# A change to a kernel

A Trainium2 kernel in Tile for eight cores. Each change is traced through the code before it is run; then its result is given, and at the end why.

## The inputs

From the reference program:

~~~python
kernel_name = 'mk_xattn_ffn_d1_seqx_r4_78718a'
~~~

The reference program's inputs, by name, type and shape, before any split over the cores:

~~~text
x: bfloat16 [4, 512, 512]
ctx_512: bfloat16 [4, 512, 128]
L0_xattn_W0: bfloat16 [8, 128, 64]
L0_xattn_a_self0: bfloat16 [8, 64]
L0_xattn_a_neigh0: bfloat16 [8, 64]
L0_xattn_b0: bfloat16 [8, 64]
L0_xattn_W1: bfloat16 [8, 512, 64]
L0_xattn_a_self1: bfloat16 [8, 64]
L0_xattn_a_neigh1: bfloat16 [8, 64]
L0_xattn_b1: bfloat16 [8, 64]
L0_ffn_gate_w: bfloat16 [64, 512]
L0_ffn_gate_up_proj: bfloat16 [64, 512, 384]
L0_ffn_down_proj: bfloat16 [64, 192, 512]
L0_ffn_shared_gate_w: bfloat16 [384, 512]
L0_ffn_shared_up_w: bfloat16 [384, 512]
L0_ffn_shared_down_w: bfloat16 [512, 384]
~~~

## The kernel

This version passes the check below.

~~~python
import ml_dtypes
import numpy as np
import concourse.bass as bass
import concourse.tile as tile
from concourse import mybir
from concourse.libnrt import PhysicalAddress, get_dma_mask_from_physical
from concourse.kernels.custom_comms.operand import DstId, remote_transfer
from concourse.kernels.custom_comms.mesh import (
    tile_mesh_reducescatter_device,
    tile_mesh_allgather_device,
)
from concourse.kernels.custom_comms.subchip_allgather import plan
BF, F32, U32 = mybir.dt.bfloat16, mybir.dt.float32, mybir.dt.uint32
ACT, ALU, AX = mybir.ActivationFunctionType, mybir.AluOpType, mybir.AxisListType
GROUPS = [list(range(8))]
P = 128
HI = 8 * 65
FT = HI + 8 * 64
XW = FT + 16
def input_shard_spec():
    all8 = ("core_a", "core_b", "hbm")
    ab = ("core_a", "core_b")
    return {
        "x": (ab, "hbm", None),
        "ctx_512": (ab, None, None),
        "L0_ffn_gate_up_proj": (all8, None, None),
        "L0_ffn_down_proj": (all8, None, None),
    }
def _consts():
    c = np.zeros((P, 8 + 1 + 128 + 1), np.float32)
    k = np.arange(P)
    e, ch = k // 16, k % 16
    c[:, 0:8] = e[:, None] == np.arange(8)[None, :]
    c[:, 8] = ch * 128 - 4096
    c[:, 9:137] = np.arange(128)[None, :]
    c[:, 137] = k
    b = np.zeros((P, 2, P), ml_dtypes.bfloat16)
    b[:, 0] = np.eye(P)
    b[:, 1] = (e[:, None] == e[None, :]) & (ch[:, None] < ch[None, :])
    s = np.zeros((16, 8, P), ml_dtypes.bfloat16)
    for h in range(8):
        s[h, h] = s[8 + h, h] = 1
    return c, b, s
def kernel(tc: tile.TileContext, ins: dict, outs: list) -> None:
    nc = tc.nc
    x, ctx = ins["x"], ins["ctx_512"]
    out = outs[0]
    W = {k[3:]: v for k, v in ins.items() if k.startswith("L0_")}
    xg = nc.dram_tensor("xg_all", [2048, 512], BF, kind="Internal")
    rt = nc.dram_tensor("rt_all", [8, 2048], F32, kind="Internal")
    partial = nc.dram_tensor("partial_sum", [2048 + P, 512], BF, kind="Internal")
    ctab, cbf, csel = (nc.inline_tensor(v, name=n) for v, n in zip(_consts(), ("ctab", "cbf", "csel")))
    with (
        tc.sbuf_pool(name="const", bufs=1) as cp,
        tc.sbuf_pool(name="work", bufs=2) as wp,
        tc.sbuf_pool(name="att", bufs=3) as ap_,
        tc.psum_pool(name="ps", bufs=1) as pp,
    ):
        half = nc.sync.partition_id() % 2
        own_off = nc.sync.snap(half * 256)
        par_off = nc.sync.snap(256 - half * 256)
        def psum(name, tag="mm", shape=(P, 512), dt=F32):
            bufs = {"mm": 1, "mg": 1}.get(tag, 2)
            return pp.tile(list(shape), dt, name=name, tag=tag, bufs=bufs)
        bc = {}
        w0 = cp.tile([P, 8, 64], BF, name="w0")
        nc.scalar.dma_start(out=w0[:], in_=W["xattn_W0"].rearrange("h f o -> f h o"))
        def load_bc(q, n):
            t = cp.tile([P, 512], BF, name="bc_" + n)
            q.dma_start(out=t[:], in_=W["xattn_" + n].rearrange("h o -> (h o)").partition_broadcast(P))
            bc[n] = t
        def load_row(q, n):
            t = cp.tile([1, 512], BF, name="row_" + n)
            q.dma_start(out=t[:], in_=W["xattn_" + n].rearrange("h o -> (h o)").unsqueeze(0))
            bc[n] = t
        cbt = cp.tile([P, 2, P], BF, name="cbt")
        idb, ltb = cbt[:, 0], cbt[:, 1]
        load_bc(nc.scalar, "a_neigh0")
        nc.gpsimd.dma_start(out=cbt[:], in_=cbf[:])
        load_bc(nc.scalar, "a_self0")
        ctxr = cp.tile([P, 2, 2, 128], BF, name="ctxr")
        nc.sync.dma_start(
            out=ctxr[:, 0], in_=ctx[0, bass.ds(own_off, 256), :].rearrange("(p j) f -> p j f", j=2))
        nc.sync.dma_start(
            out=ctxr[:, 1], in_=ctx[0, bass.ds(par_off, 256), :].rearrange("(p j) f -> p j f", j=2))
        xm = cp.tile([P, 2, 2, 256], BF, name="xm")
        xv = x[0].rearrange("(p j) f -> p j f", j=2)
        nc.sync.dma_start(out=xm[:, :, 0], in_=xv[:, :, bass.ds(own_off, 256)])
        nc.sync.dma_start(out=xm[:, :, 1], in_=xv[:, :, bass.ds(par_off, 256)])
        load_row(nc.sync, "b0")
        load_bc(nc.gpsimd, "a_neigh1")
        load_bc(nc.gpsimd, "a_self1")
        xc = cp.tile([P, 2, 512], BF, name="xc")
        nc.sync.dma_start(out=xc[:], in_=xv)
        w1 = cp.tile([P, 4, 8, 64], BF, name="w1")
        for c in range(4):
            nc.sync.dma_start(
                out=w1[:, c], in_=W["xattn_W1"][:, c * P:(c + 1) * P, :].rearrange("h p o -> p h o"))
        load_row(nc.sync, "b1")
        sel = cp.tile([16, 8, P], BF, name="sel")
        nc.sync.dma_start(out=sel[:], in_=csel[:])
        ct = cp.tile([P, 138], F32, name="ct")
        nc.sync.dma_start(out=ct[:], in_=ctab[:])
        gw = cp.tile([64, 512], BF, name="gw")
        nc.sync.dma_start(out=gw[:], in_=W["ffn_gate_w"][:, :])
        sgu = cp.tile([P, 2, 3, 512], BF, name="sgu")
        nc.sync.dma_start(out=sgu[:, 0], in_=W["ffn_shared_gate_w"].rearrange("(c p) f -> p c f", p=P))
        nc.sync.dma_start(out=sgu[:, 1], in_=W["ffn_shared_up_w"].rearrange("(c p) f -> p c f", p=P))
        sd = cp.tile([P, 4, 384], BF, name="sd")
        nc.sync.dma_start(out=sd[:], in_=W["ffn_shared_down_w"].rearrange("(c p) f -> p c f", p=P))
        zt = cp.tile([P, 512], BF, name="zt")
        nc.gpsimd.memset(zt[:], 0.0)
        nc.sync.dma_start(out=partial[:, :].rearrange("(p r) f -> p r f", p=P),
                          in_=zt[:].unsqueeze(1).to_broadcast([P, 17, 512]))
        wgu = cp.tile([P, 8, 4, 384], BF, name="wgu")
        wdn = cp.tile([96, 8, 2, 512], BF, name="wdn")
        for e in range(0, 8, 2):
            nc.sync.dma_start(
                out=wgu[:, e:e + 2],
                in_=W["ffn_gate_up_proj"][e:e + 2].rearrange("e (c p) f -> p e c f", p=P))
        for e in range(0, 8, 4):
            nc.sync.dma_start(
                out=wdn[:, e:e + 4],
                in_=W["ffn_down_proj"][e:e + 4].rearrange("e (c p) f -> p e c f", p=96))
        mhalf = cp.tile([P, 2], F32, name="mhalf")
        nc.gpsimd.memset(mhalf[:], -0.5)
        onesr = cp.tile([1, P], BF, name="onesr")
        nc.gpsimd.memset(onesr[:], 1.0)
        f0 = cp.tile([P, 4, FT], BF, name="f0", tag="f0gx")
        xo = cp.tile([P, 2, XW], BF, name="xo")
        xp = cp.tile([P, 2, XW], BF, name="xp")
        nc.gpsimd.memset(f0[:, :, 0:HI].rearrange("p c (h w) -> p c h w", h=8)[:, :, :, 64:65], 1.0)
        nc.gpsimd.memset(xo[:, :, 0:HI].rearrange("p c (h w) -> p c h w", h=8)[:, :, :, 64:65], 1.0)
        def rstd(out, var):
            ve = wp.tile([P, 1], F32, name="ve")
            nc.vector.tensor_scalar(out=ve[:], in0=var, scalar1=1e-5, scalar2=None, op0=ALU.add)
            nc.gpsimd.tensor_tensor(out=out, in0=ve[:], in1=mhalf[:, 0:1], op=ALU.pow)
        def transposes(dst, srcs, eng=None):
            pt = psum("pt", "pt", (P, 4, P), BF)
            m = srcs[0].shape[0]
            for i, s in enumerate(srcs):
                nc.tensor.transpose(pt[:, i, 0:m], s, idb[0:m, 0:m])
            src = pt[:, 0:len(srcs), 0:m]
            if len(dst.shape) == 4:
                src = src.rearrange("p (c q) m -> p c q m", c=dst.shape[1])
            (eng or nc.vector).tensor_copy(out=dst, in_=src)
        def wa_of(wa, wt, c, i, n, eng):
            tmp = wp.tile([P, 8, 64], F32, name="watmp")
            eng.tensor_tensor(out=tmp[:], in0=wt, in1=bc[n][:].rearrange("p (h o) -> p h o", h=8), op=ALU.mult)
            with nc.allow_low_precision("scores"):
                nc.vector.tensor_reduce(out=wa[:, c, i * 8:i * 8 + 8], in_=tmp[:], axis=AX.X, op=ALU.add)
        wa0 = cp.tile([P, 1, 16], BF, name="wa0")
        wa_of(wa0, w0[:], 0, 1, "a_neigh0", nc.vector)
        wa_of(wa0, w0[:], 0, 0, "a_self0", nc.vector)
        ctxT = cp.tile([P, 4, P], BF, name="ctxT")
        transposes(ctxT[:], [ctxr[:, c // 2, c % 2] for c in range(4)])
        ctxTn = ctxT[:].rearrange("f (a j) m -> f a m j", a=2)
        sn0 = cp.tile([P, 2, 8], F32, name="sn0")
        ps = psum("s0", "mm", (P, 128))
        for j in range(2):
            nc.tensor.matmul(ps[:, 8 * j:8 * j + 8], ctxT[:, j], wa0[:, 0, 0:8], start=True, stop=True)
        nc.vector.tensor_scalar(out=sn0[:].rearrange("p j h -> p (j h)"), in0=ps[:, 0:16], scalar1=-0.8,
                                scalar2=None, op0=ALU.mult)
        M = cp.tile([P, 2, 512], F32, name="M")
        M3 = cp.tile([P, 2, 3, 512], BF, name="M3")
        for j in range(2):
            xmj = xm[:, j].rearrange("p a m -> p (a m)")
            st = wp.tile([P, 6], F32, name="bnst")
            nc.vector.bn_stats(out=st[:], in_=xmj)
            mv = wp.tile([P, 2], F32, name="mv")
            nc.vector.bn_aggr(out=mv[:], in_=st[:])
            rs = wp.tile([P, 1], F32, name="rs")
            rstd(rs[:], mv[:, 1:2])
            nc.vector.tensor_scalar(out=M[:, j], in0=xmj, scalar1=mv[:, 0:1], scalar2=rs[:],
                                    op0=ALU.subtract, op1=ALU.mult)
            nc.vector.tensor_scalar(out=M[:, j], in0=M[:, j], scalar1=1.0, scalar2=1e10,
                                    op0=ALU.subtract, op1=ALU.mult)
        def split_M(j):
            t = wp.tile([P, 512], F32, name="mt")
            nc.scalar.copy(out=M3[:, j, 0], in_=M[:, j])
            nc.vector.tensor_tensor(out=t[:], in0=M[:, j], in1=M3[:, j, 0], op=ALU.subtract)
            nc.scalar.copy(out=M3[:, j, 1], in_=t[:])
            nc.vector.tensor_tensor(out=M3[:, j, 2], in0=t[:], in1=M3[:, j, 1], op=ALU.subtract)
        def split_feat(dst, mms, bias):
            ps = psum("feat")
            for i, (l, r) in enumerate(mms):
                nc.tensor.matmul(ps[:], l, r, start=(i == 0), stop=False)
            nc.tensor.matmul(ps[:], onesr[:], bias, start=False, stop=True)
            pv = ps[:].rearrange("p (h o) -> p h o", h=8)
            hi = dst[:, 0:HI].rearrange("p (h w) -> p h w", h=8)[:, :, 0:64]
            lo = dst[:, HI:FT].rearrange("p (h w) -> p h w", h=8)
            nc.scalar.copy(out=hi, in_=pv)
            nc.vector.tensor_tensor(out=lo, in0=pv, in1=hi, op=ALU.subtract)
        ON_POOL = (0, 2, 4, 6)
        G = cp.tile([P, 4, 512], F32, name="G", tag="big")
        def head_scores(g_mm, sn, j, h):
            r = ap_.tile([P, 512], F32, name="r")
            if h in ON_POOL:
                gh = G[:, ON_POOL.index(h)]
                if j == 0:
                    gb = psum("gb", "gb")
                    g_mm(gb, h, True)
                    nc.vector.tensor_copy(out=gh, in_=gb[:])
                nc.scalar.activation(out=r[:], in_=gh, func=ACT.Relu, bias=sn[:, j, h:h + 1], scale=-0.8)
                mg = ap_.tile([P, 512], F32, name="mgs", bufs=2)
                nc.gpsimd.tensor_tensor(out=mg[:], in0=M[:, j], in1=gh, op=ALU.add)
            else:
                gb = psum("gb", "gb")
                g_mm(gb, h, True)
                nc.scalar.activation(out=r[:], in_=gb[:], func=ACT.Relu, bias=sn[:, j, h:h + 1], scale=-0.8)
                mg = psum("mg", "mg")
                for k in range(3):
                    nc.tensor.matmul(mg[:], idb, M3[:, j, k], start=(k == 0), stop=False)
                g_mm(mg, h, False)
            ne = ap_.tile([P, 512], F32, name="ne", bufs=2)
            nm = ap_.tile([P, 1], F32, name="nm")
            nc.vector.tensor_tensor_reduce(out=ne[:], in0=r[:], in1=mg[:], scale=-1.0, scalar=3.0e38,
                                           op0=ALU.add, op1=ALU.min, accum_out=nm[:])
            return ne, nm
        def attention(g_mm, sn, feats, j, post):
            for hh in range(2):
                o = psum("o", "o", (P, 4, 65))
                for h4 in range(4):
                    h = hh * 4 + h4
                    ne, nm = head_scores(g_mm, sn, j, h)
                    pr = ap_.tile([P, 512], BF, name="pr")
                    nc.scalar.activation(out=pr[:], in_=ne[:], func=ACT.Exp, bias=nm[:], scale=-1.0)
                    prv = pr[:].rearrange("p (a m j) -> p a j m", a=2, j=2)
                    prT = ap_.tile([P, 4, P], BF, name="prT")
                    transposes(prT[:], [prv[:, c // 2, c % 2] for c in range(4)])
                    for c in range(4):
                        f = feats[c]
                        nc.tensor.matmul(o[:, h4, 0:65], prT[:, c], f[:, h * 65:h * 65 + 65],
                                         start=(c == 0), stop=False)
                        nc.tensor.matmul(o[:, h4, 0:64], prT[:, c], f[:, HI + h * 64:HI + h * 64 + 64],
                                         start=False, stop=(c == 3))
                ri = wp.tile([P, 4, 1], F32, name="ri")
                nc.vector.reciprocal(out=ri[:], in_=o[:, :, 64:65])
                t = wp.tile([P, 4, 64], F32, name="elt")
                nc.vector.tensor_tensor(out=t[:], in0=o[:, :, 0:64], in1=ri[:].to_broadcast([P, 4, 64]),
                                        op=ALU.mult)
                ex = wp.tile([P, 4, 64], F32, name="elx")
                nc.scalar.activation(out=ex[:], in_=t[:], func=ACT.Exp)
                nc.vector.tensor_scalar(out=ex[:], in0=ex[:], scalar1=1.0, scalar2=1.0, op0=ALU.min,
                                        op1=ALU.subtract)
                hv = wp.tile([P, 256], F32, name="hv")
                nc.vector.scalar_tensor_tensor(
                    out=hv[:], in0=t[:].rearrange("p h o -> p (h o)"), scalar=0.0,
                    in1=ex[:].rearrange("p h o -> p (h o)"), op0=ALU.max, op1=ALU.add)
                post(j, hh, hv)
        def g_mm0(ps, h, first):
            nc.tensor.matmul(ps[:].rearrange("p (a m j) -> p a m j", a=2, j=2),
                             wa0[:, 0, 8 + h:9 + h].to_broadcast([P, P]), ctxTn, start=first, stop=True)
        for c in range(4):
            split_feat(f0[:, c],
                       [(ctxT[:, c], w0[:].rearrange("p h o -> p (h o)"))], bc["b0"][:])
        split_M(0)
        wa1 = cp.tile([P, 4, 16], BF, name="wa1")
        hT = cp.tile([P, 4, 2, 2, P], BF, name="hT", tag="hlT")
        sn1 = cp.tile([P, 2, 8], F32, name="sn1")
        def split_T(dT, src, hl, j, hh):
            cols = slice(hh * 256, hh * 256 + 256)
            nc.scalar.copy(out=hl[:, 0, cols], in_=src)
            nc.vector.tensor_tensor(out=hl[:, 1, cols], in0=src, in1=hl[:, 0, cols], op=ALU.subtract)
            transposes(dT[:, 2 * hh:2 * hh + 2, :, j], [hl[:, q, (2 * hh + c) * P:(2 * hh + c + 1) * P] for c in range(2) for q in range(2)])
        hls = {}
        def post0(j, hh, hv):
            if hh == 0:
                hls[j] = wp.tile([P, 2, 512], BF, name="hl")
            split_T(hT, hv[:], hls[j], j, hh)
            if hh == 0:
                if j == 0:
                    for c in range(4):
                        wa_of(wa1, w1[:, c], c, 0, "a_self1", nc.gpsimd)
                        wa_of(wa1, w1[:, c], c, 1, "a_neigh1", nc.gpsimd)
                return
            split_feat(xo[:, j, 0:FT],
                       [(hT[:, c, q, j], w1[:, c].rearrange("p h o -> p (h o)"))
                        for c in (2, 3, 0, 1) for q in range(2)], bc["b1"][:])
            pg = psum("pg", "mm", (P, 128))
            for c in range(4):
                nc.tensor.matmul(pg[:, 0:16], hT[:, c, 0, j], wa1[:, c], start=(c == 0), stop=(c == 3))
            nc.vector.tensor_scalar(out=sn1[:, j], in0=pg[:, 0:8], scalar1=-0.8, scalar2=None, op0=ALU.mult)
            nc.vector.tensor_copy(out=xo[:, j, FT:FT + 8], in_=pg[:, 8:16])
            nc.vector.tensor_tensor(out=xo[:, j, FT + 8:FT + 16], in0=pg[:, 8:16],
                                    in1=xo[:, j, FT:FT + 8], op=ALU.subtract)
        f0s = [f0[:, c] for c in range(4)]
        attention(g_mm0, sn0, f0s, 0, post0)
        split_M(1)
        attention(g_mm0, sn0, f0s, 1, post0)
        gwT = cp.tile([P, 4, 64], BF, name="gwT")
        transposes(gwT[:], [gw[:, c * P:(c + 1) * P] for c in range(4)], nc.any)
        sguT = cp.tile([P, 2, 3, 4, P], BF, name="sguT")
        for g in range(2):
            for s in range(3):
                transposes(sguT[:, g, s], [sgu[:, g, s, c * P:(c + 1) * P] for c in range(4)], nc.any)
        sdT = cp.tile([P, 3, 4, P], BF, name="sdT")
        for s in range(3):
            transposes(sdT[:, s], [sd[:, c, s * P:(s + 1) * P] for c in range(4)], nc.any)
        with tc.collective(replica_groups=GROUPS, shared_outs=[xp[:]], sems=2) as cc:
            passed = cc.remote_sem_update_broadcast(cc.sems[1]).ins
            for arm in tc.SwitchCoreId([mybir.EngineType.Pool], n=128):
                mine = plan(2, 0)[arm.pa.phys]
                dst = [w.dst for w in mine.writes if w.dst != arm.pa.phys][0]
                pa = PhysicalAddress.from_phys(dst)
                cc.remote_dma_fused([remote_transfer(
                    dst_ids=[DstId(rid=pa.rid, pnc=pa.pnc)],
                    dma_engine_mask=get_dma_mask_from_physical(arm.pa.phys, dst),
                    remote_sem=cc.sems[0].sem, src=xo[:], dst=xp[:])])
            n_eng = bin(get_dma_mask_from_physical(0, [w.dst for w in plan(2, 0)[0].writes if w.dst != 0][0])).count("1")
            cc.wait_inc(cc.sems[0], n_eng, acquire=[xp[:]])
            cc.wait_inc(cc.sems[1], passed.remote_sem_inc(), acquire=[xp[:]])
        f1 = [xo[:, 0], xo[:, 1], xp[:, 0], xp[:, 1]]
        g1 = cp.tile([16, 2, P, 2], BF, name="g1")
        for a in range(2):
            pt = psum("pt", "pt", (P, 4, P), BF)
            for j in range(2):
                nc.tensor.transpose(pt[0:16, j], f1[2 * a + j][:, FT:FT + 16], idb)
            nc.vector.tensor_copy(out=g1[:, a].rearrange("k m j -> k j m"), in_=pt[0:16, 0:2])
        def g_mm1(ps, h, first):
            nc.tensor.matmul(ps[:], sel[:, h], g1[:].rearrange("k a m j -> k (a m j)"), start=first, stop=True)
        x2 = cp.tile([P, 2, 512], F32, name="x2")
        xnb = cp.tile([P, 2, 512], BF, name="xnb")
        xnT = cp.tile([P, 4, 2, 2, P], BF, name="xnT", tag="hlT")
        st1 = cp.tile([P, 2, 2, 6], F32, name="st1")
        vT = cp.tile([64, P, 2], F32, name="vT")
        def post1(j, hh, hv):
            cols = slice(hh * 256, hh * 256 + 256)
            nc.vector.tensor_tensor(out=x2[:, j, cols], in0=hv[:], in1=xc[:, j, cols], op=ALU.add)
            nc.vector.bn_stats(out=st1[:, j, hh], in_=x2[:, j, cols])
            if hh == 0:
                return
            mv = wp.tile([P, 2], F32, name="mv")
            nc.vector.bn_aggr(out=mv[:], in_=st1[:, j])
            rs = wp.tile([P, 1], F32, name="rs")
            rstd(rs[:], mv[:, 1:2])
            xn = wp.tile([P, 512], F32, name="xn", bufs=1)
            hl = wp.tile([P, 2, 512], BF, name="hl")
            for q in range(2):
                c2 = slice(q * 256, q * 256 + 256)
                nc.vector.tensor_scalar(out=xn[:, c2], in0=x2[:, j, c2], scalar1=mv[:, 0:1], scalar2=rs[:],
                                        op0=ALU.subtract, op1=ALU.mult)
                split_T(xnT, xn[:, c2], hl, j, q)
            nc.gpsimd.tensor_copy(out=xnb[:, j], in_=hl[:, 0])
            ps = psum("logit", "mm", (P, 128))
            for c in range(4):
                for q in range(2):
                    nc.tensor.matmul(ps[:, 0:64], xnT[:, c, q, j], gwT[:, c],
                                     start=(c == 0 and q == 0), stop=(c == 3 and q == 1))
            nmx = wp.tile([P, 1], F32, name="nmx")
            nc.vector.tensor_reduce(out=nmx[:], in_=ps[:, 0:64], axis=AX.X, op=ALU.max, negate=True)
            sm = wp.tile([P, 1], F32, name="gsm")
            ex = wp.tile([P, 64], F32, name="gex")
            nc.scalar.activation(out=ex[:], in_=ps[:, 0:64], func=ACT.Exp, bias=nmx[:], scale=1.0,
                                 accum_out=sm[:])
            nc.vector.reciprocal(out=sm[:], in_=sm[:])
            nc.vector.tensor_scalar(out=ex[:], in0=ex[:], scalar1=sm[:], scalar2=None, op0=ALU.mult)
            t8 = wp.tile([P, 8], F32, name="t8")
            nc.vector.max(out=t8[:], in_=ex[:])
            gt = wp.tile([P, 64], F32, name="ggt")
            cnt = wp.tile([P, 1], F32, name="gcnt")
            nc.vector.tensor_scalar(out=gt[:], in0=ex[:], scalar1=t8[:, 5:6], scalar2=0.0, op0=ALU.is_gt,
                                    op1=ALU.add, accum_out=cnt[:])
            eq = wp.tile([P, 64], F32, name="geq")
            nc.vector.tensor_scalar(out=eq[:], in0=ex[:], scalar1=t8[:, 5:6], scalar2=None, op0=ALU.is_equal)
            pf = wp.tile([P, 64], F32, name="gpf")
            nc.vector.tensor_tensor_scan(out=pf[:], data0=eq[:], data1=eq[:], initial=cnt[:], op0=ALU.add,
                                         op1=ALU.bypass)
            nc.vector.scalar_tensor_tensor(out=eq[:], in0=pf[:], scalar=6.5, in1=eq[:], op0=ALU.is_lt, op1=ALU.mult)
            nc.vector.tensor_tensor(out=gt[:], in0=gt[:], in1=eq[:], op=ALU.add)
            val = wp.tile([P, 64], F32, name="gval")
            vb16 = wp.tile([P, 64], BF, name="gvb")
            nc.vector.scalar_tensor_tensor(out=val[:], in0=ex[:], scalar=1.0, in1=gt[:], op0=ALU.add,
                                           op1=ALU.mult)
            nc.vector.tensor_scalar(out=vb16[:], in0=val[:], scalar1=1.0, scalar2=None, op0=ALU.subtract)
            pt = psum("pt", "pt", (P, 4, P), BF)
            nc.tensor.transpose(pt[0:64, 0], vb16[:], idb)
            nc.vector.tensor_copy(out=vT[:, :, j], in_=pt[0:64, 0])
        attention(g_mm1, sn1, f1, 0, post1)
        attention(g_mm1, sn1, f1, 1, post1)
        xg_v = xg[:, :].rearrange("(q j) f -> q (j f)", j=2)
        with tc.collective(replica_groups=GROUPS, shared_outs=[rt[:, :], xg[:, :]], sems=2) as cc:
            n0 = cc.remote_dma_broadcast_einops(
                rt[:, :], vT[:].rearrange("e p j -> e (p j)"), remote_sem=cc.sems[0],
                rearrange="R (S e) t -> S e (R t)")
            n1 = cc.remote_dma_broadcast_einops(
                xg_v, xnb[:].rearrange("p j f -> p (j f)"), remote_sem=cc.sems[1],
                repeat="R p f -> S (R p) f")
            cc.wait_inc(cc.sems[0], n0, acquire=[rt[:, :]])
            cc.wait_inc(cc.sems[1], n1, acquire=[xg[:, :]])
        hid = cp.tile([P, 3, 2, P], BF, name="shid")
        for s in range(3):
            ps = psum("mm2", "gb")
            for g in range(2):
                for c in range(4):
                    nc.tensor.matmul(ps[:, g * 256:(g + 1) * 256], sguT[:, g, s, c],
                                     xnT[:, c, 0].rearrange("p j m -> p (j m)"), start=(c == 0), stop=(c == 3))
            th = wp.tile([P, 256], F32, name="sth")
            nc.scalar.activation(out=th[:], in_=ps[:, 0:256], func=ACT.Tanh, scale=0.5)
            nc.vector.scalar_tensor_tensor(out=th[:], in0=th[:], scalar=1.0, in1=ps[:, 0:256], op0=ALU.add,
                                           op1=ALU.mult)
            nc.vector.tensor_tensor(out=hid[:, s].rearrange("p j m -> p (j m)"), in0=th[:], in1=ps[:, 256:512],
                                    op=ALU.mult)
        base = cp.tile([P, 2, 512], F32, name="base")
        for j in range(2):
            ps = psum("mm2", "gb")
            for s in range(3):
                nc.tensor.matmul(ps[:], hid[:, s, j], sdT[:, s].rearrange("p c m -> p (c m)"),
                                 start=(s == 0), stop=(s == 2))
            nc.vector.scalar_tensor_tensor(out=base[:, j], in0=ps[:], scalar=0.5, in1=x2[:, j], op0=ALU.mult,
                                           op1=ALU.add)
        va = cp.tile([P, P], F32, name="va")
        nc.sync.dma_start(out=va[:], in_=rt[:, :].rearrange("e (c t) -> (e c) t", t=P))
        mk = cp.tile([P, P], F32, name="mk")
        nc.vector.tensor_scalar(out=mk[:], in0=va[:], scalar1=0.0, scalar2=None, op0=ALU.is_ge)
        cs = cp.tile([P, P], F32, name="cs")
        nc.vector.tensor_tensor_scan(out=cs[:], data0=mk[:], data1=mk[:], initial=0.0, op0=ALU.add, op1=ALU.bypass)
        vb = cp.tile([P, P], BF, name="vb")
        nc.gpsimd.tensor_copy(out=vb[:], in_=va[:])
        tot = cp.tile([P, 1], BF, name="tot")
        nc.vector.tensor_copy(out=tot[:], in_=cs[:, 127:128])
        iota = ct[:, 9:137]
        ps = psum("mm2", "gb")
        nc.tensor.matmul(ps[:, 0:1], ltb, tot[:], start=True, stop=True)
        eb = cp.tile([P, 1], F32, name="eb")
        nc.vector.tensor_copy(out=eb[:], in_=ps[:, 0:1])
        en = cp.tile([P, 1], F32, name="en")
        nc.vector.tensor_tensor(out=en[:], in0=eb[:], in1=tot[:], op=ALU.add)
        csg = cp.tile([P, 129], BF, name="csg")
        nc.vector.tensor_scalar(out=csg[:, 0:128], in0=cs[:], scalar1=eb[:], scalar2=None, op0=ALU.add)
        nc.vector.tensor_copy(out=csg[:, 128:129], in_=ct[:, 8:9])
        oh = cp.tile([P, P], F32, name="oh")
        nc.vector.tensor_scalar(out=oh[:], in0=iota, scalar1=eb[:], scalar2=None, op0=ALU.is_ge)
        nc.vector.scalar_tensor_tensor(out=oh[:], in0=iota, scalar=en[:], in1=oh[:], op0=ALU.is_lt, op1=ALU.mult)
        ohe = cp.tile([P, 8, P], BF, name="ohe")
        for e in range(8):
            nc.vector.tensor_scalar(out=ohe[:, e], in0=oh[:], scalar1=ct[:, e:e + 1], scalar2=None,
                                    op0=ALU.mult)
        cnt = cp.tile([P, 8], F32, name="cnt")
        cof = cp.tile([P, 8], F32, name="cof")
        for e in range(8):
            ps = psum("mm2", "gb")
            nc.tensor.matmul(ps[:, 0:129], ohe[:, e], csg[:], start=True, stop=True)
            le = wp.tile([P, P], F32, name="le")
            nc.vector.tensor_scalar(out=le[:], in0=ps[:, 0:128], scalar1=ct[:, 137:138], scalar2=0.0,
                                    op0=ALU.is_le, op1=ALU.add, accum_out=cnt[:, e:e + 1])
            nc.vector.tensor_copy(out=cof[:, e:e + 1], in_=ps[:, 128:129])
        ix = cp.tile([P, 8], F32, name="ix")
        nc.vector.scalar_tensor_tensor(out=ix[:], in0=cnt[:], scalar=4096.0, in1=cof[:], op0=ALU.add, op1=ALU.add)
        ig = cp.tile([P, 8], U32, name="ig")
        nc.vector.tensor_scalar(out=ig[:], in0=ix[:], scalar1=2047.0, scalar2=None, op0=ALU.min)
        trash = cp.tile([P, 1], F32, name="trash")
        nc.vector.tensor_scalar(out=trash[:], in0=ct[:, 137:138], scalar1=2048.0, scalar2=None, op0=ALU.add)
        isc = cp.tile([P, 8], U32, name="isc")
        nc.vector.tensor_scalar(out=isc[:], in0=ix[:], scalar1=trash[:], scalar2=None, op0=ALU.min)
        wt = cp.tile([P, 8], F32, name="wt")
        for e in range(8):
            ps = psum("mm2", "gb")
            nc.tensor.matmul(ps[:, 0:128], ohe[:, e], vb[:], start=True, stop=True)
            wsel = wp.tile([P, P], F32, name="wsel")
            nc.vector.scalar_tensor_tensor(out=wsel[:], in0=iota, scalar=cnt[:, e:e + 1], in1=ps[:, 0:128],
                                           op0=ALU.is_equal, op1=ALU.mult, accum_out=wt[:, e:e + 1])
        nc.vector.tensor_scalar(out=wt[:], in0=wt[:], scalar1=0.5, scalar2=None, op0=ALU.mult)
        gx = cp.tile([P, 8, 512], BF, name="gx", tag="f0gx")
        for e in range(8):
            nc.gpsimd.indirect_dma_start(
                out=gx[:, e], out_offset=None, in_=xg[:, :],
                in_offset=bass.IndirectOffsetOnAxis(ap=ig[:, e:e + 1], axis=0))
        for e in range(8):
            gxT = wp.tile([P, 4, P], BF, name="gxT")
            transposes(gxT[:], [gx[:, e, c * P:(c + 1) * P] for c in range(4)], nc.any)
            ps = psum("gu", "gb", (96, 4, P))
            for i in range(4):
                for c in range(4):
                    nc.tensor.matmul(ps[:, i], wgu[:, e, c, i * 96:(i + 1) * 96], gxT[:, c],
                                     start=(c == 0), stop=(c == 3))
            th = wp.tile([96, 2, P], F32, name="eth")
            nc.scalar.activation(out=th[:], in_=ps[:, 0:2], func=ACT.Tanh, scale=0.5)
            nc.vector.scalar_tensor_tensor(out=th[:], in0=th[:], scalar=1.0, in1=ps[:, 0:2], op0=ALU.add,
                                           op1=ALU.mult)
            hd = wp.tile([96, 2, P], BF, name="ehd")
            nc.vector.tensor_tensor(out=hd[:], in0=th[:], in1=ps[:, 2:4], op=ALU.mult)
            po = psum("eo", "o")
            for i in range(2):
                nc.tensor.matmul(po[:], hd[:, i], wdn[:, e, i], start=(i == 0), stop=(i == 1))
            eo = wp.tile([P, 512], BF, name="eob", bufs=4)
            nc.scalar.activation(out=eo[:], in_=po[:], func=ACT.Copy, scale=wt[:, e:e + 1])
            nc.gpsimd.indirect_dma_start(
                out=partial[:, :], out_offset=bass.IndirectOffsetOnAxis(ap=isc[:, e:e + 1], axis=0),
                in_=eo[:], in_offset=None, compute_op=ALU.add)
        rsum = cp.tile([P, 1024], BF, name="rsum")
        tile_mesh_reducescatter_device(
            tc, rsum[:], partial[0:2048, :].rearrange("(q j) f -> q (j f)", j=2), "R (S p) f -> S p f",
            replica_groups=GROUPS)
        fin = cp.tile([P, 1024], BF, name="fin")
        nc.vector.tensor_tensor(out=fin[:], in0=rsum[:], in1=base[:].rearrange("p j f -> p (j f)"), op=ALU.add)
        fall = cp.tile([P, 8, 1024], BF, name="fall", tag="big")
        tile_mesh_allgather_device(tc, fall[:], fin[:], "R p f -> S p R f", replica_groups=GROUPS)
        nc.sync.dma_start(
            out=out.rearrange("b (h p j) f -> p (b h) (j f)", h=2, j=2), in_=fall[:])
~~~

## The check

Each version is built for the chip and then run in the instruction-level simulator with its race detector on. The run must end, and the outputs must be finite and agree with the reference within bounds. A version can fail by a data race, a semaphore race, a deadlock, NaN or inf, wrong values, a read of memory that it has not written, or a refusal by the build. The simulator fills memory that was never written with NaN and refuses most reads of bytes that still belong to an earlier tile. Tile gives a tile its slot at its first write; tiles of one tag take their slots in the order in which the code first writes them, while other ready work may be reordered; a deadlock over slots is found when the kernel is built. The race detector takes semaphore waits and drains, with what follows from them, as order. Queue order serves between TensorE's matmuls and transposes, except in the row-tile case below; on another engine it does not order a compute instruction's write after an earlier compute instruction's read, whatever the distance. It also counts as data races, when nothing orders them, two engines on one PSUM bank and 32-partition quadrant, reads included; two matmuls from different row tiles of one tiling mode into one bank and quadrant; and two Pool instructions in which different Q7 cores both read or both write the same 16 partitions, the cores being counted from each operand's start partition. A wait on an engine's compute instruction covers its earlier compute instructions. Most reads of SBUF or PSUM bytes last written under another tensor's name are refused, padding included.

## Change 1, to the kernel above

~~~diff
--- before.py
+++ after.py
@@ -193,90 +193,129 @@
             nc.vector.tensor_tensor(out=lo, in0=pv, in1=hi, op=ALU.subtract)
         ON_POOL = (0, 2, 4, 6)
         G = cp.tile([P, 4, 512], F32, name="G", tag="big")
-        def head_scores(g_mm, sn, j, h):
-            r = ap_.tile([P, 512], F32, name="r")
-            if h in ON_POOL:
-                gh = G[:, ON_POOL.index(h)]
-                if j == 0:
+        def attention(g_mm, sn, feats, post, extra):
+            tiles = [(j, h) for j in range(2) for h in range(8)]
+            st, fill = {}, list(extra)
+            def scores(t):
+                j, h = tiles[t]
+                r = ap_.tile([P, 512], F32, name="r")
+                if h in ON_POOL:
+                    gh = G[:, ON_POOL.index(h)]
+                    src = gh
+                    if j == 0:
+                        gb = psum("gb", "gb")
+                        g_mm(gb, h, True)
+                        src = gb[:]
+                        nc.vector.tensor_copy(out=gh, in_=src)
+                    mg = ap_.tile([P, 512], F32, name="mgs", bufs=2)
+                    nc.gpsimd.tensor_tensor(out=mg[:], in0=M[:, j], in1=gh, op=ALU.add)
+                else:
                     gb = psum("gb", "gb")
                     g_mm(gb, h, True)
-                    nc.vector.tensor_copy(out=gh, in_=gb[:])
-                nc.scalar.activation(out=r[:], in_=gh, func=ACT.Relu, bias=sn[:, j, h:h + 1], scale=-0.8)
-                mg = ap_.tile([P, 512], F32, name="mgs", bufs=2)
-                nc.gpsimd.tensor_tensor(out=mg[:], in0=M[:, j], in1=gh, op=ALU.add)
-            else:
-                gb = psum("gb", "gb")
-                g_mm(gb, h, True)
-                nc.scalar.activation(out=r[:], in_=gb[:], func=ACT.Relu, bias=sn[:, j, h:h + 1], scale=-0.8)
-                mg = psum("mg", "mg")
-                for k in range(3):
-                    nc.tensor.matmul(mg[:], idb, M3[:, j, k], start=(k == 0), stop=False)
-                g_mm(mg, h, False)
-            ne = ap_.tile([P, 512], F32, name="ne", bufs=2)
-            nm = ap_.tile([P, 1], F32, name="nm")
-            nc.vector.tensor_tensor_reduce(out=ne[:], in0=r[:], in1=mg[:], scale=-1.0, scalar=3.0e38,
-                                           op0=ALU.add, op1=ALU.min, accum_out=nm[:])
-            return ne, nm
-        def attention(g_mm, sn, feats, j, post):
-            for hh in range(2):
-                o = psum("o", "o", (P, 4, 65))
-                for h4 in range(4):
-                    h = hh * 4 + h4
-                    ne, nm = head_scores(g_mm, sn, j, h)
-                    pr = ap_.tile([P, 512], BF, name="pr")
-                    nc.scalar.activation(out=pr[:], in_=ne[:], func=ACT.Exp, bias=nm[:], scale=-1.0)
-                    prv = pr[:].rearrange("p (a m j) -> p a j m", a=2, j=2)
-                    prT = ap_.tile([P, 4, P], BF, name="prT")
-                    transposes(prT[:], [prv[:, c // 2, c % 2] for c in range(4)])
-                    for c in range(4):
-                        f = feats[c]
-                        nc.tensor.matmul(o[:, h4, 0:65], prT[:, c], f[:, h * 65:h * 65 + 65],
-                                         start=(c == 0), stop=False)
-                        nc.tensor.matmul(o[:, h4, 0:64], prT[:, c], f[:, HI + h * 64:HI + h * 64 + 64],
-                                         start=False, stop=(c == 3))
+                    src = gb[:]
+                    mg = psum("mg", "mg")
+                    for k in range(3):
+                        nc.tensor.matmul(mg[:], idb, M3[:, j, k], start=(k == 0), stop=False)
+                    g_mm(mg, h, False)
+                nc.scalar.activation(out=r[:], in_=src, func=ACT.Relu, bias=sn[:, j, h:h + 1], scale=-0.8)
+                st[t] = [r, mg]
+            def maxes(t):
+                r, mg = st[t]
+                ne = ap_.tile([P, 512], F32, name="ne", bufs=2)
+                nm = ap_.tile([P, 1], F32, name="nm")
+                nc.vector.tensor_tensor_reduce(out=ne[:], in0=r[:], in1=mg[:], scale=-1.0, scalar=3.0e38,
+                                               op0=ALU.add, op1=ALU.min, accum_out=nm[:])
+                st[t] = [ne, nm]
+            def exps(t):
+                ne, nm = st[t]
+                pr = ap_.tile([P, 512], BF, name="pr")
+                nc.scalar.activation(out=pr[:], in_=ne[:], func=ACT.Exp, bias=nm[:], scale=-1.0)
+                st[t] = pr
+            def turn(t):
+                prv = st[t][:].rearrange("p (a m j) -> p a j m", a=2, j=2)
+                prT = ap_.tile([P, 4, P], BF, name="prT")
+                transposes(prT[:], [prv[:, c // 2, c % 2] for c in range(4)])
+                st[t] = prT
+            def values(t):
+                j, h = tiles[t]
+                if h % 4 == 0:
+                    st["o"] = psum("o", "o", (P, 4, 65))
+                o, prT = st["o"], st.pop(t)
+                for c in range(4):
+                    f = feats[c]
+                    nc.tensor.matmul(o[:, h % 4, 0:65], prT[:, c], f[:, h * 65:h * 65 + 65],
+                                     start=(c == 0), stop=False)
+                    nc.tensor.matmul(o[:, h % 4, 0:64], prT[:, c], f[:, HI + h * 64:HI + h * 64 + 64],
+                                     start=False, stop=(c == 3))
+                if h % 4 == 3:
+                    fill.insert(0, finish(j, h // 4, o))
+            def finish(j, hh, o):
                 ri = wp.tile([P, 4, 1], F32, name="ri")
                 nc.vector.reciprocal(out=ri[:], in_=o[:, :, 64:65])
                 t = wp.tile([P, 4, 64], F32, name="elt")
                 nc.vector.tensor_tensor(out=t[:], in0=o[:, :, 0:64], in1=ri[:].to_broadcast([P, 4, 64]),
                                         op=ALU.mult)
+                yield
                 ex = wp.tile([P, 4, 64], F32, name="elx")
                 nc.scalar.activation(out=ex[:], in_=t[:], func=ACT.Exp)
+                yield
                 nc.vector.tensor_scalar(out=ex[:], in0=ex[:], scalar1=1.0, scalar2=1.0, op0=ALU.min,
                                         op1=ALU.subtract)
                 hv = wp.tile([P, 256], F32, name="hv")
                 nc.vector.scalar_tensor_tensor(
                     out=hv[:], in0=t[:].rearrange("p h o -> p (h o)"), scalar=0.0,
                     in1=ex[:].rearrange("p h o -> p (h o)"), op0=ALU.max, op1=ALU.add)
-                post(j, hh, hv)
+                fill.append(post(j, hh, hv))
+            def work(n=1):
+                while fill and n:
+                    try:
+                        next(fill[0])
+                        n -= 1
+                    except StopIteration:
+                        fill.pop(0)
+            n = len(tiles)
+            with tc.manual_schedule():
+                for step in range(n + 4):
+                    for lag, stage in ((2, exps), (4, values), (0, scores), (2, turn), (1, maxes)):
+                        if 0 <= step - lag < n:
+                            stage(step - lag)
+                    work(2)
+                work(-1)
         def g_mm0(ps, h, first):
             nc.tensor.matmul(ps[:].rearrange("p (a m j) -> p a m j", a=2, j=2),
                              wa0[:, 0, 8 + h:9 + h].to_broadcast([P, P]), ctxTn, start=first, stop=True)
         for c in range(4):
-            split_feat(f0[:, c],
-                       [(ctxT[:, c], w0[:].rearrange("p h o -> p (h o)"))], bc["b0"][:])
+            split_feat(f0[:, c], [(ctxT[:, c], w0[:].rearrange("p h o -> p (h o)"))], bc["b0"][:])
         split_M(0)
+        split_M(1)
         wa1 = cp.tile([P, 4, 16], BF, name="wa1")
         hT = cp.tile([P, 4, 2, 2, P], BF, name="hT", tag="hlT")
         sn1 = cp.tile([P, 2, 8], F32, name="sn1")
+        def scores_of_w1():
+            for c in range(4):
+                for i, n in enumerate(("a_self1", "a_neigh1")):
+                    tmp = wp.tile([P, 8, 64], F32, name="watmp")
+                    nc.gpsimd.tensor_tensor(out=tmp[:], in0=w1[:, c], op=ALU.mult,
+                                            in1=bc[n][:].rearrange("p (h o) -> p h o", h=8))
+                    yield
+                    with nc.allow_low_precision("scores"):
+                        nc.vector.tensor_reduce(out=wa1[:, c, i * 8:i * 8 + 8], in_=tmp[:], axis=AX.X, op=ALU.add)
         def split_T(dT, src, hl, j, hh):
             cols = slice(hh * 256, hh * 256 + 256)
             nc.scalar.copy(out=hl[:, 0, cols], in_=src)
+            yield
             nc.vector.tensor_tensor(out=hl[:, 1, cols], in0=src, in1=hl[:, 0, cols], op=ALU.subtract)
-            transposes(dT[:, 2 * hh:2 * hh + 2, :, j], [hl[:, q, (2 * hh + c) * P:(2 * hh + c + 1) * P] for c in range(2) for q in range(2)])
+            yield
+            transposes(dT[:, 2 * hh:2 * hh + 2, :, j],
+                       [hl[:, q, (2 * hh + c) * P:(2 * hh + c + 1) * P] for c in range(2) for q in range(2)])
+            yield
         hls = {}
         def post0(j, hh, hv):
             if hh == 0:
                 hls[j] = wp.tile([P, 2, 512], BF, name="hl")
-            split_T(hT, hv[:], hls[j], j, hh)
+            yield from split_T(hT, hv[:], hls[j], j, hh)
             if hh == 0:
-                if j == 0:
-                    for c in range(4):
-                        wa_of(wa1, w1[:, c], c, 0, "a_self1", nc.gpsimd)
-                        wa_of(wa1, w1[:, c], c, 1, "a_neigh1", nc.gpsimd)
                 return
-            split_feat(xo[:, j, 0:FT],
-                       [(hT[:, c, q, j], w1[:, c].rearrange("p h o -> p (h o)"))
-                        for c in (2, 3, 0, 1) for q in range(2)], bc["b1"][:])
             pg = psum("pg", "mm", (P, 128))
             for c in range(4):
                 nc.tensor.matmul(pg[:, 0:16], hT[:, c, 0, j], wa1[:, c], start=(c == 0), stop=(c == 3))
@@ -284,10 +323,12 @@
             nc.vector.tensor_copy(out=xo[:, j, FT:FT + 8], in_=pg[:, 8:16])
             nc.vector.tensor_tensor(out=xo[:, j, FT + 8:FT + 16], in0=pg[:, 8:16],
                                     in1=xo[:, j, FT:FT + 8], op=ALU.subtract)
-        f0s = [f0[:, c] for c in range(4)]
-        attention(g_mm0, sn0, f0s, 0, post0)
-        split_M(1)
-        attention(g_mm0, sn0, f0s, 1, post0)
+            yield
+            split_feat(xo[:, j, 0:FT],
+                       [(hT[:, c, q, j], w1[:, c].rearrange("p h o -> p (h o)"))
+                        for c in range(4) for q in range(2)], bc["b1"][:])
+            yield
+        attention(g_mm0, sn0, [f0[:, c] for c in range(4)], post0, [scores_of_w1()])
         gwT = cp.tile([P, 4, 64], BF, name="gwT")
         transposes(gwT[:], [gw[:, c * P:(c + 1) * P] for c in range(4)], nc.any)
         sguT = cp.tile([P, 2, 3, 4, P], BF, name="sguT")
@@ -328,31 +369,35 @@
             cols = slice(hh * 256, hh * 256 + 256)
             nc.vector.tensor_tensor(out=x2[:, j, cols], in0=hv[:], in1=xc[:, j, cols], op=ALU.add)
             nc.vector.bn_stats(out=st1[:, j, hh], in_=x2[:, j, cols])
+            yield
             if hh == 0:
                 return
             mv = wp.tile([P, 2], F32, name="mv")
             nc.vector.bn_aggr(out=mv[:], in_=st1[:, j])
             rs = wp.tile([P, 1], F32, name="rs")
             rstd(rs[:], mv[:, 1:2])
+            yield
             xn = wp.tile([P, 512], F32, name="xn", bufs=1)
             hl = wp.tile([P, 2, 512], BF, name="hl")
             for q in range(2):
                 c2 = slice(q * 256, q * 256 + 256)
                 nc.vector.tensor_scalar(out=xn[:, c2], in0=x2[:, j, c2], scalar1=mv[:, 0:1], scalar2=rs[:],
                                         op0=ALU.subtract, op1=ALU.mult)
-                split_T(xnT, xn[:, c2], hl, j, q)
+                yield from split_T(xnT, xn[:, c2], hl, j, q)
             nc.gpsimd.tensor_copy(out=xnb[:, j], in_=hl[:, 0])
             ps = psum("logit", "mm", (P, 128))
             for c in range(4):
                 for q in range(2):
                     nc.tensor.matmul(ps[:, 0:64], xnT[:, c, q, j], gwT[:, c],
                                      start=(c == 0 and q == 0), stop=(c == 3 and q == 1))
+            yield
             nmx = wp.tile([P, 1], F32, name="nmx")
             nc.vector.tensor_reduce(out=nmx[:], in_=ps[:, 0:64], axis=AX.X, op=ALU.max, negate=True)
             sm = wp.tile([P, 1], F32, name="gsm")
             ex = wp.tile([P, 64], F32, name="gex")
             nc.scalar.activation(out=ex[:], in_=ps[:, 0:64], func=ACT.Exp, bias=nmx[:], scale=1.0,
                                  accum_out=sm[:])
+            yield
             nc.vector.reciprocal(out=sm[:], in_=sm[:])
             nc.vector.tensor_scalar(out=ex[:], in0=ex[:], scalar1=sm[:], scalar2=None, op0=ALU.mult)
             t8 = wp.tile([P, 8], F32, name="t8")
@@ -373,11 +418,11 @@
             nc.vector.scalar_tensor_tensor(out=val[:], in0=ex[:], scalar=1.0, in1=gt[:], op0=ALU.add,
                                            op1=ALU.mult)
             nc.vector.tensor_scalar(out=vb16[:], in0=val[:], scalar1=1.0, scalar2=None, op0=ALU.subtract)
+            yield
             pt = psum("pt", "pt", (P, 4, P), BF)
             nc.tensor.transpose(pt[0:64, 0], vb16[:], idb)
             nc.vector.tensor_copy(out=vT[:, :, j], in_=pt[0:64, 0])
-        attention(g_mm1, sn1, f1, 0, post1)
-        attention(g_mm1, sn1, f1, 1, post1)
+        attention(g_mm1, sn1, f1, post1, [])
         xg_v = xg[:, :].rearrange("(q j) f -> q (j f)", j=2)
         with tc.collective(replica_groups=GROUPS, shared_outs=[rt[:, :], xg[:, :]], sems=2) as cc:
             n0 = cc.remote_dma_broadcast_einops(
~~~

### Trace

1. Hunks in order.
- Hunk 1: `head_scores` and the per-j `attention` become one pipelined `attention` over 16 tiles inside `tc.manual_schedule()`. It touches tags r, mgs, ne, nm, pr, prT, ri, elt, elx, hv and PSUM tags gb, mg, o, pt. The Relu's input for even h at j=0 becomes `gb`.
- Same hunk: `split_M(1)` moves earlier; `scores_of_w1` replaces the `wa_of` calls for wa1; `split_T` and `post0` become generators.
- Hunk 2: the pg block goes before `split_feat`, whose chunk order becomes 0..3; a single layer-0 call remains.
- Hunks 3 and 4: `post1` becomes a generator with yields, and layer 1 has a single call. No semaphores, shapes or pools change.

2. Stage skew. The loop has 20 steps (`range(n + 4)`, n=16). In step s the order is exps(s-2), values(s-4), scores(s), turn(s-2), maxes(s-1), then `work(2)`.
- Step 0: scores(0). Step 1: scores(1), maxes(0). Step 2: exps(0), scores(2), turn(0), maxes(1). Step 4: exps(2), values(0), scores(4), turn(2), maxes(3).
- Step 19: values(15) only.
- The `st[t]` chain is [r,mg], [ne,nm], pr, prT, then pop. Each stage finds the kind it unpacks: exps(t) at t+2 follows maxes(t) at t+1, turn(t) follows exps(t) in the same step, and values(t) comes at t+4. It closes.

3. Can a slot wait on a reader that comes later in the code? Live ranges are taken by hand.
- r: from step t to maxes(t) at t+1, two live against 3 bufs.
- mgs: even t, ended at t+1, before the next at t+2.
- ne (2 bufs): maxes(t) at t+1, read by exps(t) at the head of t+2, before maxes(t+1).
- nm: the same, with 3 bufs.
- pr: both ends lie in step t+2.
- prT (3 bufs): turn(t) at t+2; values(t) at t+4 precedes turn(t+2) of that step, so two are live.
- mg (1 bank): odd t, matmuls at t, read by maxes at t+1, next allocation at t+2.
- gb (2 banks): all readers are in the same `scores` call.
- o (2 banks): opened at h%4==0. values(3) is in step 7, finish reads o in step 7's `work`, and the next o was due at step 8.
Every release lies earlier in code order than the write that needs it, so in-order issue gives no cycle here.

4. The fill list. `scores_of_w1` has 8 yields. Steps 0 to 3 take two each, and step 4 runs the last reduce and pops. Its pending `watmp` is reduced before the next multiply is issued, so one is live against 2 bufs. wa1 is complete at step 4.
- values(3), step 7: finish(0,0) goes to the front, and both nexts run it (reciprocal and multiply, then Exp).
- Step 8: it forms hv and appends post0(0,0). StopIteration then pops index 0, which is still finish, because the append went to the end. The copy and the subtract follow.
- Step 9: transposes, then the return.
- post0(0,1): finish at step 11, copy and subtract at step 12, transposes and pg at step 13, `split_feat` at step 14.
- post0(1,0) spans steps 16 and 17; finish(1,1) starts at 19.
- `work(-1)`: n goes -1, -2, and so on, always truthy, so it drains until `fill` is empty.
Nothing is left unissued.

5. Does pg read hT or wa1 before they are written? pg reads `hT[:, c, 0, j]` for all c and `wa1[:, c]`. Chunks 0 and 1 come from post0(j,0), which was appended earlier and is exhausted first; chunks 2 and 3 come from the `yield from split_T` just before. wa1 was finished at step 4. For j=1, hT is written at step 17 and in the drain. `hls[1]` is created in post0(1,0). It closes.

6. PSUM tag mm has one bank. pg is written and read three times within one chunk; feat follows in the next chunk. In layer 1 `logit` is held across one yield until the Exp. Generators inserted in between are only finish, which allocates no mm tile, and later posts wait behind in the list. It closes.

7. Layer 1 fill with the longer post1(0,1): 11 yields.
- Step 12: chunks 1 and 2. Step 13: 3, 4. Step 14: 5, 6. Step 15: finish(1,0) goes in front. Step 16: it ends and appends post1(1,0) at the back, and chunks 7, 8 run. Step 17: 9, 10. Step 18: 11, then the vT tail, then post1(1,0) chunk 1. Step 19: finish(1,1).
- hv of (1,0) lives from step 16 to 18; the next hv comes in the drain, and there are 2 bufs.
- xn has 1 buf: post1(0,1) is done with it before post1(1,1) starts.
- mv, rs, hl and vb16: one per j, and finish uses none of them.
- hl slots of layer 0 had their last reads by the end of the layer-0 drain.
vT, xnb and x2 are complete for both j before the collective that follows. It closes.

8. The new PSUM access: `src = gb[:]`, read by `nc.vector.tensor_copy(out=gh, in_=src)` and then by the ScalarE Relu. Formerly the Relu read G, so data order held the two engines apart. Could VectorE and ScalarE read one bank at once? The Trainium skill's PSUM page counts read against read on one bank × quadrant as a collision, so an order is needed. No data flows between these two reads. Both are accesses to one tile `gb`, however, and Tile puts order between any two engines' accesses to the same bank of a tensor, reads included. The block sets issue order; nothing printed removes dependency tracking. The values are identical fp32, so Relu's input is unchanged. It closes on that tracking.

9. G reuse. j=0 writes `G[:, h/2]` at step h; the j=1 tiles read it at step 8+h, and no write falls between, as copies happen only for `j == 0`. Layer 1's writes come after layer 0's last reads, with ordinary write-after-read tracking on the tile. The Pool add of M[:, j] and gh works from partition 0 on 128 partitions in SBUF only, legal for GpSimd. It closes.

10. Accumulation in o. Four column groups share a bank; each opens with `start=(c == 0)` and ends before the next group's start. The Trainium skill says matmuls on TensorE complete in program order and that a start clears bits, not data. Finished groups keep their sums, and interleaved scores and transposes go to other banks. For mg the three M3 parts and then `g_mm(mg, h, False)` stay consecutive. `M3[:, 1]` is now written before the loop by the moved `split_M(1)`, ahead of tile 9's read. It closes.

11. Small matters. The new `split_feat` chunk order only permutes an fp32 sum. `allow_low_precision` encloses the reduce and no yield. `nc.any` does not appear inside the manual block. No tile grows and PSUM stays at 1+1+2+2+2 = 8 banks. Closures take `st`, `fill` and `post` per call, and `work`'s n is its own parameter.

12. Weighing. No step reached a failure. The riskiest access is the double read of `gb` at j=0, even h, held by bank tracking within the one tile; second is in-order slot use, held by the live ranges of steps 3 and 7. The remaining doubt is how `tc.manual_schedule()` is carried out, which the printed lines do not show. The forecast is a pass.

Verdict before the run: it passes the check (chance of passing: 84 in 100).

### Result

The version passed the check.

## Why change 1 passed

A near version deadlocked:

~~~text
concourse.bass_interp.DeadlockException: Deadlock detected!
Tile xn_1534 (needed by I-1536, InstTensorScalarPtr from kernel.py::384) is waiting for a slot of tag 'xn' (without tag= or offset=, a tile's tag is its name) of pool 'work' (bufs=1); all of that tag's slots are held by xn_1505.
If the tiles on a line above must be live at the same time, raise bufs= for their tag or give some of them another tag.
Core 0, ins I-1537, InstTensorCopy from kernel.py::305 deadlocked waiting for instruction I-1536, InstTensorScalarPtr from kernel.py::384 to complete in instruction I-1537
[cut]
~~~

From that version to this one:

~~~diff
--- before.py
+++ after.py
@@ -266,5 +266,5 @@
                     out=hv[:], in0=t[:].rearrange("p h o -> p (h o)"), scalar=0.0,
                     in1=ex[:].rearrange("p h o -> p (h o)"), op0=ALU.max, op1=ALU.add)
-                yield from post(j, hh, hv)
+                fill.append(post(j, hh, hv))
             def work(n=1):
                 while fill and n:
@@ -280,5 +280,5 @@
                         if 0 <= step - lag < n:
                             stage(step - lag)
-                    work()
+                    work(2)
                 work(-1)
         def g_mm0(ps, h, first):
~~~

The weakest place is `xn = wp.tile([P, 512], F32, name="xn", bufs=1)` in `post1`, now a generator that can stop between writing `xn` and its last read. Tile gives slots at first write, in code order, and the near version's deadlock fits issue in that order inside `tc.manual_schedule()`, whose code is not printed. A second `xn` placed before the first one's last reader therefore waits on an instruction issued later.

In this version `fill.append(post(j, hh, hv))` puts each post at the back, so `post1(1,1)` starts only after `post1(0,1)` is exhausted. Only `finish`, which uses no `xn`, goes in front.

The near version had `yield from post(j, hh, hv)`, which ran the post inside the `finish` that `fill.insert(0, ...)` puts in front, at one chunk per step. Recounted for layer 1, `post1(0,1)` writes the first half of `xn` at step 18 and still has that half's subtract and the whole second half to issue. At step 19 `finish(1,1)` goes in front, and in the drain, `work(-1)`, its post asks for `xn` before `post1(0,1)` resumes. The message names this tag: xn_1534 waits while xn_1505 holds the only slot; `post1` allocates `xn` only past its return for `hh == 0`, so once per j, and by the count these two belong to j=1 and j=0.

By count the append alone fixes the order, and `work(2)` alone would also finish the last `xn` read at step 16 (neither was run alone).

The trace in hindsight. The forecast was right. Step 7 decided it: it walks `post1(0,1)` through its 11 yields, finds `post1(1,0)` queued "at the back", and closes `xn` with "post1(0,1) is done with it before post1(1,1) starts". 

Step 12 ranked the double read of `gb` first; the near run shows that the queue order around `xn` was the weaker place. Step 8's "nothing printed removes dependency tracking" rests on the unprinted `tc.manual_schedule()`. The pass settles for the simulator that the `gb` reads were ordered and that no slot cycle remains; it settles nothing about the chip.

To carry over. When post-processing is split into generators interleaved under in-order issue, check for each tag with `bufs=1` that no second user can be put ahead of a suspended first one. Count the yields against the steps up to the last read of the tile.
